# A change to a kernel

A Trainium2 kernel in Tile. Each change is traced through the code before it is run; then its result is given, and at the end why.

## The inputs

From the reference program:

~~~python
kernel_name = 'mk_adaln_ffn_d1_seqx_r4_4a0a41'
~~~

The reference program's inputs, by name, type and shape:

~~~text
x: float32 [2, 1024, 256]
cond_1024: float32 [2, 256]
L0_cond_Wx: float32 [256, 256]
L0_cond_Wh: float32 [256, 256]
L0_cond_b: float32 [256]
L0_ffn_gate_w: float32 [8, 256]
L0_ffn_wg: float32 [8, 1024, 256]
L0_ffn_wu: float32 [8, 1024, 256]
L0_ffn_wd: float32 [8, 256, 1024]
~~~

## The kernel

This version passes the check below.

~~~python
from contextlib import ExitStack
import concourse.bass as bass
import concourse.tile as tile
from concourse import mybir
from concourse.bass import ds
from concourse._compat import with_exitstack
F32 = mybir.dt.float32
F32R = mybir.dt.float32r
F16 = mybir.dt.float16
I32 = mybir.dt.int32
U32 = mybir.dt.uint32
AF = mybir.ActivationFunctionType
ALU = mybir.AluOpType
AX = mybir.AxisListType
PSUM = bass.MemoryType.PSUM
DRAM = bass.MemoryType.DRAM
P = 128
D = 256
NT = 2048
L = 16
R = 16
E = 8
FF = 1024
NIC = FF // P
SPE = NT // P
MT = 4
CAPS = (632, 608, 520, 472, 464, 464)
FIRST = 2
FIRST_CAP = 504
TAIL = 2
ROW = D + E
S0 = 8
S16 = 28
GROUPS = (5, 3, 5, 3)
NA = 8
ET = 2
TOL = 2.0**-18
BIG = 1.5 * 2.0**23 * P
class Pools:
    pass
class InOrder:
    def __init__(self, tc, engine):
        self.tc, self.engine = tc, engine
    def __getattr__(self, name):
        f = getattr(self.engine, name)
        return lambda *a, **k: self.tc.keep_in_program_order(f(*a, **k))
@with_exitstack
def rnn_moe(ctx, tc, xT, xrows, h0T, Wx, Wh, b, gw, W, out):
    nc = tc.nc
    pe = tc.keep_in_program_order
    vec, act, pool = (InOrder(tc, e) for e in (nc.vector, nc.scalar, nc.gpsimd))
    cst = ctx.enter_context(tc.tile_pool(name="cst", bufs=1))
    dram = ctx.enter_context(tc.tile_pool(name="dram", bufs=1, space=DRAM))
    ov = ctx.enter_context(tc.tile_pool(name="ov", bufs=1))
    wctx = ctx.enter_context(ExitStack())
    rows_d = dram.tile([NT, ROW], F32, name="rows_d")
    landed = dram.tile([1, E], F32, name="landed")
    ig = cst.tile([P, 2, P + E], F32, name="ig")
    ident = cst.tile([P, P], F32, name="ident")
    iota_i = cst.tile([P, P], I32, name="iota_i")
    iota_f = cst.tile([P, P], F32, name="iota_f")
    part_i = cst.tile([P, R], I32, name="part_i")
    tokp1 = cst.tile([P, R], F32, name="tokp1")
    tok16 = cst.tile([P, R, 2], F16, name="tok16")
    iota16 = cst.tile([P, P], F16, name="iota16")
    reach = [-(-sum(GROUPS[: g + 1]) // 2) * 2 for g in range(len(GROUPS))]
    count16 = [iota16 if n == SPE else cst.tile([P, E * n], F16, name=f"count{n}") for n in reach]
    trash = cst.tile([P, E * SPE // MT, MT], F32, name="trash").rearrange("p a b -> p (a b)")
    trash_i = cst.tile([P, E * SPE // MT, MT], I32, name="trash_i")
    upper = cst.tile([P, P], F16, name="upper")
    ones16 = cst.tile([P, P], F16, name="ones16")
    base = cst.tile([P, E], F16, name="base")
    keyc = cst.tile([P, E], F32, name="keyc")
    most = cst.tile([P, E, SPE], F32, name="most")
    nc.gpsimd.iota(iota_i, pattern=[[1, P]], base=0, channel_multiplier=0)
    nc.gpsimd.iota(part_i, pattern=[[P, R]], base=1, channel_multiplier=1)
    nc.gpsimd.iota(trash_i, pattern=[[0, E * SPE // MT], [P, MT]], base=NT + 1, channel_multiplier=1)
    def constants(part):
        if part == 0:
            vec.tensor_copy(iota_f, iota_i)
            vec.tensor_copy(tokp1, part_i)
            vec.tensor_scalar(ident, iota_f, 1.0, tokp1[:, 0:1], ALU.add, ALU.is_equal)
        elif part == 1:
            vec.tensor_scalar(upper, iota_f, 1.0, tokp1[:, 0:1], ALU.add, ALU.is_gt)
            vec.tensor_copy(ig[:, 0, 0:P], ident)
            vec.tensor_copy(ig[:, 1, E : P + E], ident)
            vec.tensor_copy(iota16, iota_f)
            for n, t in zip(reach, count16):
                if n < SPE:
                    vec.tensor_copy(t.rearrange("p (e j) -> p e j", e=E), iota_f.rearrange("p (e j) -> p e j", e=E)[:, :, 0:n])
            vec.tensor_copy(tok16, tokp1.unsqueeze(2).to_broadcast([P, R, 2]))
        elif part == 2:
            vec.tensor_copy(trash, trash_i.rearrange("p a b -> p (a b)"))
            vec.memset(ones16, 1.0)
            vec.tensor_scalar(base, iota_f[:, 0:E], float(SPE), None, ALU.mult)
        else:
            vec.tensor_scalar(keyc, iota_f[:, 0:E], FIRST - 0.5, 2.0**17, ALU.is_lt, ALU.mult)
            vec.scalar_tensor_tensor(keyc, iota_f[:, 0:E], float(8 * P * SPE + 1), keyc, ALU.mult, ALU.add)
    def thresholds():
        pool.tensor_scalar(most, iota_f[:, 0:SPE].unsqueeze(1).to_broadcast([P, E, SPE]), float(P), None, ALU.mult)
        caps = CAPS + (FIRST_CAP,) * FIRST
        for cap in dict.fromkeys(caps):
            k, n, full = caps.index(cap), caps.count(cap), cap // P
            pool.memset(most[:, k : k + n, 0:full], 2.0**20)
            if cap % P:
                pool.memset(most[:, k : k + n, full : full + 1], float(cap))
    pl = Pools()
    def open_pools(c):
        pl.wpool = c.enter_context(tc.tile_pool(name="wpool", bufs=2))
        pl.rawp = c.enter_context(tc.tile_pool(name="rawp", bufs=3))
        pl.hidp = c.enter_context(tc.tile_pool(name="hidp", bufs=4))
        pl.gp = c.enter_context(tc.tile_pool(name="gp", bufs=13))
        pl.pgu = c.enter_context(tc.tile_pool(name="pgu", bufs=4, space=PSUM))
        pl.ptp = c.enter_context(tc.tile_pool(name="ptp", bufs=2, space=PSUM))
        pl.py = c.enter_context(tc.tile_pool(name="py", bufs=1, space=PSUM))
    def open_late_pools(c):
        pl.yp = c.enter_context(tc.tile_pool(name="yp", bufs=4))
        pl.exp_ = c.enter_context(tc.tile_pool(name="extra", bufs=2))
    open_pools(wctx)
    rt = wctx.enter_context(tc.tile_pool(name="rt", bufs=2))
    def pgu_tile():
        return pl.pgu.tile([P, 512], F32, name="pgu_t", tag="pgu")
    def ptr_tile():
        return pl.ptp.tile([P, 512], F32, name="ptr", tag="ptr")
    def y_tile(i):
        return pl.py.tile([P, 512], F32, name=f"yb{i}")
    def raw_tile():
        return pl.rawp.tile([P, 2048], F32, name="raw", tag="raw")
    def split_tiles():
        t = {}
        for nm in ("gu_g", "gu_u"):
            t[nm] = [pl.wpool.tile([P, 2, FF], F32R, name=f"{nm}{i}", tag=f"{nm}{i}") for i in range(2)]
        t["d"] = [pl.wpool.tile([P, NIC, D], F32R, name=f"wd{i}", tag=f"wd{i}") for i in range(2)]
        return t
    def flat(t):
        return t.rearrange("p a c -> p (a c)")
    NAMES = ("gu_g", "gu_u", "d")
    def split_piece(t, raws, n):
        c, o = n // 2, n % 2 * 1024
        hi, lo = (flat(v)[:, o : o + 1024] for v in t[NAMES[c]])
        raw = raws[c][:, o : o + 1024]
        act.copy(hi, raw)
        return lambda: vec.tensor_tensor(lo, raw, hi.bitcast(F32), ALU.subtract)
    inv = cst.tile([P, P], F32, name="inv")
    gidx = cst.tile([P, P], I32, name="gidx")
    sidx = cst.tile([P, P], I32, name="sidx")
    flags = cst.tile([P, 3], F32, name="flags")
    flags_i = cst.tile([P, 3], I32, name="flags_i")
    inv_e = cst.tile([P, ET], F32, name="inv_e")
    def gather_index(gi, v):
        vec.tensor_scalar(gi, v, -1.0, 0.0, ALU.add, ALU.max)
    def scatter_index(si, v, e_):
        vec.scalar_tensor_tensor(e_, v, 0.0, trash[:, 0 : v.shape[1]], ALU.is_equal, ALU.mult)
        vec.scalar_tensor_tensor(si, v, -1.0, e_, ALU.add, ALU.add)
    early = split_tiles()
    hall = [flat(t).bitcast(F32).rearrange("p (r c) -> p r c", r=R) for t in early["gu_g"]]
    xs = [flat(t).bitcast(F32) for t in early["gu_u"]]
    spare = [flat(t) for t in early["d"]]
    w_first = split_tiles()
    pl.xp = wctx.enter_context(tc.tile_pool(name="xp", bufs=2))
    def token_parts(pool, n):
        return [pool.tile([P, 2, n * P], F32R, name=f"{nm}{n}") for nm in ("xhi", "xlo")]
    def transpose_tokens(x, tiles, which, ks, pt=None):
        n = len(ks) * len(which) * P
        pt = ptr_tile()[:, 0:n] if pt is None else pt[:, 0:n]
        pt = pt.rearrange("p (k i c) -> p k i c", k=len(ks), i=len(which))
        for m, k in enumerate(ks):
            for j, i in enumerate(which):
                pe(nc.tensor.transpose(pt[:, m, j, :], tiles[i][:, k * (P + E) : k * (P + E) + P], ident))
        c = slice(which[0] * P, (which[-1] + 1) * P)
        kk = slice(ks[0], ks[-1] + 1)
        pf = pt.rearrange("p k i c -> p k (i c)")
        hi, lo = (t[:, kk, c] for t in x)
        act.copy(hi, pf)
        vec.tensor_tensor(lo, pf, hi.bitcast(F32), ALU.subtract)
    c1 = wctx.enter_context(ExitStack())
    rp = c1.enter_context(tc.tile_pool(name="rp", bufs=1))
    hp = c1.enter_context(tc.tile_pool(name="hp", bufs=3))
    wx = rp.tile([P, 2, D], F32, name="wx")
    wh = rp.tile([P, 2, D], F32, name="wh")
    bs = rp.tile([P, 2], F32, name="bs")
    h0 = rp.tile([P, 2, 2], F32, name="h0")
    zl = cst.tile([P, P], F32, name="zl")
    warm = rt.tile([P, 1], F32, name="warm")
    z16 = cst.tile([P, 512], F16, name="z16")
    vec.memset(zl, 0.0)
    pool.memset(z16, 0.0)
    def load_x(eng, a, c):
        for k in range(2):
            eng.dma_start(xs[k][:, a:c], xT[k * P : (k + 1) * P, a:c])
    nc.sync.dma_start(wx, Wx.rearrange("(k p) h -> p k h", p=P))
    load_x(act, 1024, 1280)
    nc.sync.dma_start(bs, b.rearrange("(j p) -> p j", p=P))
    act.activation(warm, zl[:, 0:1], AF.Silu)
    for c in range(4):
        constants(c)
    load_x(nc.sync, 1280, 1536)
    nc.sync.dma_start(h0, h0T.rearrange("(k p) b -> p k b", p=P))
    nc.sync.dma_start(wh, Wh.rearrange("(k p) h -> p k h", p=P))
    for a, c in ((1536, 2048), (0, 512), (512, 1024)):
        load_x(nc.sync, a, c)
    gwv = gw.rearrange("(k p) e -> p k e", p=P)
    nc.sync.dma_start(ig[:, 0, P : P + E], gwv[:, 0, :])
    nc.sync.dma_start(ig[:, 1, 0:E], gwv[:, 1, :])
    def start_output():
        nc.sync.dma_start(out[0:NT, :], xrows)
        nc.sync.dma_start(out[NT : NT + MT * P, :], xrows[0 : MT * P, :])
    wh16 = rp.tile([P, 2, D], F16, name="wh16")
    wxs = [rp.tile([P, 2, D], F32R, name=f"wx{i}") for i in range(2)]
    xparts = [
        [spare[0][:, o + i * 512 : o + (i + 1) * 512].rearrange("p (k t) -> p k t", k=2) for i in range(2)]
        for o in (0, 1024)
    ]
    xw = [
        pl.hidp.tile([P, 512], F32R, name=nm, tag=nm).bitcast(F32).rearrange("p (j i t) -> p j i t", j=2, i=2)
        for nm in ("hh", "hl")
        for _ in range(4)
    ]
    acc = [[pgu_tile()[:, 0:P] for j in range(2)] for a in range(2)]
    pos_ps = y_tile(0)[:, 0 : (max(GROUPS) + 1) * E].rearrange("p (i e) -> p i e", e=E)
    inv_ps = y_tile(1)[:, 0:P]
    def fl(t):
        return t.rearrange("p b q -> p (b q)")
    def bq(t):
        return t.rearrange("p (b q) -> p b q", b=2)
    for _ in range(2):
        for a in range(2):
            for j in range(2):
                pe(nc.tensor.matmul(acc[a][j], lhsT=zl, rhs=zl, start=True, stop=True, skip_group_check=True))
    order = [(S0 // 2 + m) % (R // 2) for m in range(R // 2)]
    def x_first(i):
        r = S0 + i
        pt = ptr_tile()[:, 0 : 2 * P].rearrange("p (j t) -> p j t", j=2)
        for j in range(2):
            for k in range(2):
                pe(nc.tensor.matmul(pt[:, j, :], lhsT=wx[:, k, j * P : (j + 1) * P], rhs=xs[k][:, r * P : (r + 1) * P], start=(k == 0), stop=(k == 1)))
        vec.tensor_tensor(xw[r // 2][:, :, i, :], pt, bs.unsqueeze(2).to_broadcast([P, 2, P]), ALU.add)
    def x_split(n, k, eng, low=pool):
        m = order[n]
        hi, lo = (t[:, k, :] for t in xparts[n % 2])
        x = xs[k][:, m * 2 * P : (m + 1) * 2 * P]
        (act.copy if eng is act else eng.tensor_copy)(hi, x)
        low.tensor_tensor(lo, x, hi.bitcast(F32), ALU.subtract)
    def x_product(n, j):
        m = order[n]
        pt = ptr_tile()[:, 0 : 2 * P]
        ops = [(wxs[a][:, k, j * P : (j + 1) * P], xparts[n % 2][c][:, k, :]) for k in range(2) for a, c in ((0, 0), (1, 0), (0, 1))]
        for i, (l, r) in enumerate(ops):
            pe(nc.tensor.matmul(pt, lhsT=l, rhs=r, start=(i == 0), stop=(i == len(ops) - 1)))
        return pt
    def x_store(n, j, pt):
        vec.tensor_scalar(xw[order[n]][:, j].rearrange("p i t -> p (i t)"), pt, bs[:, j : j + 1], None, ALU.add)
    def seed(s, fresh=None):
        sh = 3 - s // L
        r = s % L
        for j in range(2):
            to = bq(acc[s % 2][j])[:, :, sh:64]
            if j == 1 and fresh is not None:
                vec.tensor_scalar(to, bq(fresh[:, r % 2 * P : (r % 2 + 1) * P])[:, :, 0 : 64 - sh], bs[:, j : j + 1], None, ALU.add)
            else:
                copy = act.copy if j == 1 and s >= 50 else vec.tensor_copy
                copy(to, bq(xw[r // 2][:, j, r % 2, :])[:, :, 0 : 64 - sh])
    early_tiles, late_tiles = [], []
    NO = len(CAPS)
    NS = -(-max(CAPS) // P)
    valid = ov.tile([P, E, SPE], F32, name="valid")
    key = ov.tile([P, E], F32, name="key")
    cnt = ov.tile([P, E], F32, name="cnt")
    ohk = ov.tile([P, E, E], F32, name="ohk")
    place = ov.tile([P, E, E], F32, name="place")
    rk = ov.tile([P, E], F32, name="rk")
    eid = ov.tile([P, E], F32, name="eid")
    eid_i = ov.tile([P, E], I32, name="eid_i")
    slot5 = ov.tile([P, NO, NS, E], F32, name="slot5")
    slots = ov.tile([P, NO * NS], F32, name="slots")
    gi5 = ov.tile([P, NO * NS], I32, name="gi5")
    si5 = ov.tile([P, NO * NS], I32, name="si5")
    gap = ov.tile([P, 1], F32, name="gap")
    tie = ov.tile([P, R], F32, name="tie")
    eq = ov.tile([P, NO * NS], F32, name="eq")
    sel = ov.tile([P, R, E], F16, name="sel")
    hot_space = spare[1].bitcast(F16)
    groups = []
    for g, n in enumerate(GROUPS):
        r0 = sum(GROUPS[:g])
        gr = {"r0": r0, "n": n, "count": count16[g], "reach": reach[g]}
        o = r0 // NA * GROUPS[1] * ROW if g % 2 else 0
        gr["rows"] = xs[g % 2][:, o : o + n * ROW].rearrange("p (i c) -> p i c", c=ROW)
        o = g % 2 * 2 * GROUPS[2] * (P + E * reach[2])
        gr["am"] = hot_space[:, o : o + 2 * n * P].rearrange("p (i m) -> p i m", m=P)
        o += 2 * n * P
        gr["bv"] = hot_space[:, o : o + 2 * n * E * reach[g]].rearrange("p (i m) -> p i m", m=E * reach[g])
        groups.append(gr)
    def route_tile(gr, r, before_copy=lambda: None):
        i = r - gr["r0"]
        if i == 0:
            gr["mx"] = rt.tile([P, gr["n"], 8], F32, name="mx")
        pt = ptr_tile()[:, 0:ROW]
        for k in range(2):
            pe(nc.tensor.matmul(pt[:, k * P : (k + 1) * P + E], lhsT=hall[k][:, r, :], rhs=ig[:, k, :], start=(k == 0), stop=(k == 1), skip_group_check=True))
        before_copy()
        act.copy(gr["rows"][:, i, :], pt)
    def route_max(gr, r):
        i = r - gr["r0"]
        vec.max(gr["mx"][:, i, :], gr["rows"][:, i, P : P + E])
    def route_choice(gr):
        n = gr["n"]
        gr["oh"] = oh = rt.tile([P, n, 2, E], F32, name="oh")
        vec.tensor_tensor(
            oh,
            gr["rows"][:, :, P : P + E].unsqueeze(2).to_broadcast([P, n, 2, E]),
            gr["mx"][:, :, 0:2].unsqueeze(3).to_broadcast([P, n, 2, E]),
            ALU.is_equal,
        )
        vec.tensor_tensor(sel[:, gr["r0"] : gr["r0"] + n, :], oh[:, :, 0, :], oh[:, :, 1, :], ALU.max)
        gr["dl"] = dl = rt.tile([P, n], F32, name="dl")
        vec.tensor_tensor(dl, gr["mx"][:, :, 1], gr["mx"][:, :, 0], ALU.subtract)
        eq2 = rt.tile([P, n, 2], F32, name="eq2")
        vec.tensor_tensor(eq2, gr["mx"][:, :, 0:2], gr["mx"][:, :, 1:3], ALU.is_equal)
        bad = tie[:, gr["r0"] : gr["r0"] + n]
        vec.tensor_reduce(bad, eq2, AX.X, ALU.max)
        gr["big"] = big = rt.tile([P, n], F32, name="big")
        vec.tensor_scalar(big, bad, 256.0 * P, BIG, ALU.mult, ALU.add)
    def rows_out(gr, cs):
        a, b = gr["r0"] * P, (gr["r0"] + gr["n"]) * P
        for o, e in cs:
            pe(nc.sync.dma_start(rows_d[a:b, o:e].rearrange("(i p) c -> p i c", p=P), gr["rows"][:, :, o:e]))
    def route_weight(gr):
        gr["th"] = rt.tile([P, gr["n"]], F32, name="th")
        act.activation(gr["th"], gr["dl"], AF.Tanh, scale=0.5)
    def route_position(gr):
        n, r0 = gr["n"], gr["r0"]
        w = n + 1
        ops = [(ones16, base.unsqueeze(1).to_broadcast([P, w, E]), pos_ps[:, 0:w, :]), (upper, sel[:, r0 : r0 + n, :], pos_ps[:, 0:n, :])]
        for r in range(r0 + n):
            m = max(0, r - r0 + 1)
            ops.append((ones16, sel[:, r : r + 1, :].to_broadcast([P, w - m, E]), pos_ps[:, m:w, :]))
        for m, (l, x, o) in enumerate(ops):
            pe(nc.tensor.matmul(
                o.rearrange("p i e -> p (i e)"), lhsT=l, rhs=x,
                start=(m == 0), stop=(m == len(ops) - 1), skip_group_check=True))
    def route_code(gr):
        n = gr["n"]
        rows = route_rows(gr)
        tmp = rt.tile([P, n, 2, E], F32, name="tmp")
        next(rows)
        vec.tensor_tensor(tmp, gr["oh"], pos_ps[:, 0:n, :].unsqueeze(2).to_broadcast([P, n, 2, E]), ALU.mult)
        code = rt.tile([P, n, 2], F32, name="code")
        next(rows, None)
        vec.tensor_reduce(code, tmp, AX.X, ALU.add)
        vv = rt.tile([P, n, 2], F32, name="vv")
        vec.scalar_tensor_tensor(vv, code, 0.5 - P / 2, gr["big"].unsqueeze(2).to_broadcast([P, n, 2]), ALU.add, ALU.add)
        gr["v"] = v = rt.tile([P, 2 * n, 2], F16, name="v")
        twice = lambda t: t.rearrange("p i c -> p (i c)").unsqueeze(2).to_broadcast([P, 2 * n, 2])
        vec.tensor_scalar(v, twice(vv), -BIG, 1.0 / P, ALU.add, ALU.mult)
        gr["m"] = m = rt.tile([P, 2 * n, 2], F16, name="m")
        vec.scalar_tensor_tensor(m, v, -float(P), twice(code), ALU.mult, ALU.add)
    def early_gap():
        vec.tensor_scalar(gap, pos_ps[:, GROUPS[1], 0:1], -1.0 / P, float(ET), ALU.mult, ALU.add)
        vec.tensor_scalar(base[:, 0:1], gap, 0.0, None, ALU.max)
    def route_onehot(gr, part):
        n = gr["n"]
        if part == 1:
            sh = [P, n, E * gr["reach"], 2]
            bv = gr["bv"].rearrange("p (i c) (m t) -> p i (c m) t", c=2, t=2)
            vec.tensor_tensor(bv, bv, tok16[:, gr["r0"] : gr["r0"] + n, :].unsqueeze(2).to_broadcast(sh), ALU.mult)
            return
        hot, x, count = ((gr["bv"], gr["v"], gr["count"]), None, (gr["am"], gr["m"], iota16))[part]
        sh = [P, 2 * n, count.shape[1] // 2, 2]
        count = count.rearrange("p (m t) -> p m t", t=2).unsqueeze(1).to_broadcast(sh)
        vec.tensor_tensor(hot.rearrange("p i (m t) -> p i m t", t=2), count, x.unsqueeze(2).to_broadcast(sh), ALU.is_equal)
    def route_slots(gr, i):
        for c in range(2):
            first = gr["r0"] + i == 0 and c == 0
            last = gr["r0"] + i == R - 1 and c == 1
            to = inv_ps.rearrange("p (e j) -> p e j", e=E)[:, :, 0 : gr["reach"]]
            bv = gr["bv"][:, 2 * i + c, :].rearrange("p (e j) -> p e j", e=E)
            pe(nc.tensor.matmul(to, lhsT=gr["am"][:, 2 * i + c, :], rhs=bv, start=first, stop=last, skip_group_check=True))
    def route_rows(gr):
        n, th = gr["n"], gr["th"]
        pr = rt.tile([P, n, 2], F32, name="pr")
        vec.tensor_scalar(pr[:, :, 0], th, -0.5, 0.5, ALU.mult, ALU.add)
        yield
        vec.tensor_scalar(pr[:, :, 1], th, 0.5, 0.5, ALU.mult, ALU.add)
        ohp = rt.tile([P, n, 2, E], F32, name="ohp")
        pool.tensor_tensor(ohp, gr["oh"], pr.unsqueeze(3).to_broadcast([P, n, 2, E]), ALU.mult)
        pool.tensor_tensor(gr["rows"][:, :, P : P + E], ohp[:, :, 0, :], ohp[:, :, 1, :], ALU.add)
    def gather(idx, rows=rows_d):
        xg = pl.gp.tile([P, ROW], F32, name="xg")
        nc.gpsimd.indirect_dma_start(
            out=xg, out_offset=None, in_=rows[:, :],
            in_offset=bass.IndirectOffsetOnAxis(ap=idx, axis=0),
        )
        return xg
    def scatter(idx, y):
        return nc.gpsimd.indirect_dma_start(
            out=out[:, :], out_offset=bass.IndirectOffsetOnAxis(ap=idx, axis=0),
            in_=y, in_offset=None, compute_op=ALU.add,
        )
    def early_slots():
        gather_index(gidx[:, 0:ET], inv_ps[:, 0:ET])
        vec.tensor_copy(inv_e, inv_ps[:, 0:ET])
        eq_e = rt.tile([P, ET], F32, name="eq_e")
        scatter_index(sidx[:, 0:ET], inv_e, eq_e)
        early_tiles.extend(gather(gidx[:, i : i + 1], rows_d[0 : NA * P, :]) for i in range(ET))
        pe(nc.sync.dma_start(landed, early_tiles[-1][0:1, 0:E]))
    x4 = token_parts(pl.xp, MT)
    def early_turn(i):
        transpose_tokens(x4, early_tiles, [i], [0, 1], pgu_tile())
    def all_slots():
        n = SPE * (FIRST - 1) + MT
        gather_index(gidx[:, ET:n], inv_ps[:, ET:n])
        vec.tensor_copy(inv, inv_ps)
        late_tiles.extend(gather(gidx[:, i : i + 1]) for i in range(ET, MT))
        vec.scalar_tensor_tensor(key, pos_ps[:, GROUPS[-1], :], 8.0, keyc, ALU.mult, ALU.subtract)
        vec.scalar_tensor_tensor(cnt, iota_f[:, 0:E], -float(P * SPE), pos_ps[:, GROUPS[-1], :], ALU.mult, ALU.add)
        scatter_index(sidx[:, ET:n], inv[:, ET:n], eq[:, 0 : n - ET])
    def expert_order():
        row = lambda t: t.unsqueeze(1).to_broadcast([P, E, E])
        col = lambda t: t.unsqueeze(2).to_broadcast([P, E, E])
        vec.tensor_tensor(place, row(key), col(key), ALU.is_gt)
        vec.tensor_reduce(rk, place, AX.X, ALU.add)
        vec.tensor_tensor(ohk, row(rk), col(iota_f[:, 0:E]), ALU.is_equal)
        yield
        vec.tensor_tensor(place, ohk, row(iota_f[:, 0:E]), ALU.mult)
        vec.tensor_reduce(eid, place, AX.X, ALU.add)
        vec.tensor_copy(eid_i, eid)
        yield
        vec.tensor_tensor(place, ohk, row(cnt), ALU.mult)
        vec.tensor_reduce(cnt, place, AX.X, ALU.add)
        vec.tensor_tensor(valid, cnt.unsqueeze(2).to_broadcast([P, E, SPE]), most, ALU.is_gt)
        yield
        sh = [P, NO, NS, E]
        of = inv.rearrange("p (e j) -> p j e", e=E)[:, 0:NS, :]
        vec.tensor_tensor(slot5, of.unsqueeze(1).to_broadcast(sh), ohk[:, 0:NO, :].unsqueeze(2).to_broadcast(sh), ALU.mult)
        vec.tensor_reduce(slots.rearrange("p (k j) -> p k j", k=NO), slot5, AX.X, ALU.add)
        yield
        sv = slots.rearrange("p (k j) -> p k j", k=NO)
        vec.scalar_tensor_tensor(sv, valid[:, 0:NO, 0:NS], 0.0, sv, ALU.is_equal, ALU.mult)
        gather_index(gi5, slots)
        scatter_index(si5, slots, eq)
        yield
        vec.tensor_reduce(flags[:, 1:2], valid, AX.XY, ALU.add)
    first_raws = [{}, {}]
    def first_load(e, c):
        first_raws[e][c] = raw_tile()
        nc.sync.dma_start(first_raws[e][c], W[e][:, c * 2048 : (c + 1) * 2048])
    def first_weights(c, o):
        hi, lo = (flat(v) for v in w_first[NAMES[c]])
        raw = first_raws[0][c]
        cc = slice(o, o + 512)
        if c == 0:
            pool.tensor_copy(hi[:, cc], raw[:, cc])
        else:
            act.copy(hi[:, cc], raw[:, cc])
        (pool if c == 0 else vec).tensor_tensor(lo[:, cc], raw[:, cc], hi[:, cc].bitcast(F32), ALU.subtract)
    df = ov.tile([P, 2, 2, 63], F32, name="df")
    def chunk_starts():
        for k in range(2):
            vec.tensor_tensor(df[:, k], inj[47][0][:, k, :, 1:64], bq(hall[k][:, L - 1, :])[:, :, 0:63], ALU.subtract)
    todo = {}
    def at(step, f, *args):
        todo.setdefault(step, []).append(lambda: f(*args))
    def run(step):
        for t in sorted(t for t in todo if t <= step):
            for f in todo.pop(t):
                f()
    for c in range(3):
        at(16 + c, first_load, 0, c)
        at(36 + 4 * c, first_load, 1, c)
        for o in range(4):
            at((22, 29, 37)[c] + 2 * o, first_weights, c, 512 * o)
    at(28, start_output)
    at(40, thresholds)
    maxima = {r: r + 49.5 for r in range(R)}
    maxima.update({5: 55, 8: 58, 9: 59, 10: 60, 11: 61, 13: 62.3, 14: 63.2, 15: 64.13})
    for g, gr in enumerate(groups):
        for r in range(gr["r0"], gr["r0"] + gr["n"]):
            at(r + 49, route_tile, gr, r, *((lambda: early_turn(1),) if r == 14 else ()))
            at(maxima[r], route_max, gr, r)
    def group(g, choice, weight, position, code, hot, slots):
        gr = groups[g]
        at(choice, route_choice, gr)
        at(weight, route_weight, gr)
        at(choice + 0.01, rows_out, gr, ((0, P), (P + E, ROW)))
        at(position, route_position, gr)
        at(code, route_code, gr)
        at(code, rows_out, gr, ((P, P + E),))
        for part, t in enumerate(hot):
            at(t, route_onehot, gr, part)
        for i in range(gr["n"]):
            at(slots, route_slots, gr, i)
    group(0, 53.5, 53.6, 54.5, 54.5, (54.6, 56.2, 57.9), 59.5)
    group(1, 56.5, 56.7, 57, 57, (57.1, 57.1, 58), 59.9)
    at(58.1, early_gap)
    at(59.9, early_slots)
    group(2, 61.5, 61.6, 62, 62, (62.4, 64.135, 64.2), 66.6)
    at(62.5, early_turn, 0)
    group(3, 64.13, 64.14, 65.12, 65.13, (65.2, 66.2, 67.2), 68.15)
    at(68.15, all_slots)
    at(71.2, chunk_starts)
    inj = {}
    for s, q in ((15, 2), (31, 1), (47, 0)):
        t = (rp if q else ov).tile([P, 2, 2, 64], F16 if s + 1 < S16 else F32, name=f"inj{s}")
        inj[s] = (t, q)
        if q:
            nc.gpsimd.memset(t[:, :, :, 0:q], 0.0)
        for k in range(2):
            nc.gpsimd.tensor_copy(t[:, k, :, q], h0[:, k, :])
    vec.tensor_copy(flat(wxs[0]), flat(wx))
    vec.tensor_tensor(flat(wxs[1]), flat(wx), flat(wxs[0]).bitcast(F32), ALU.subtract)
    for k in range(2):
        x_split(1, k, act, (vec, pool)[k])
    x_first(0)
    vec.tensor_copy(wh16, wh)
    x_first(1)
    seed(S0 + 1)
    x_store(1, 0, x_product(1, 0))
    prev = None
    for s in range(S0, 64):
        if s > S0:
            blocks = [(0, 0), (1, 0), (0, 1), (1, 1)] if s % 2 == 0 else [(0, 0), (0, 1), (1, 0), (1, 1)]
            w = wh16 if s < S16 else wh
            for i, (j, k) in enumerate(blocks):
                if i == 2:
                    run(s - 0.5)
                pe(nc.tensor.matmul(acc[s % 2][j], lhsT=w[:, k, j * P : (j + 1) * P], rhs=prev[k], start=False, stop=True, skip_group_check=True))
        n, late = (s - S0 + 3) // 2, None
        if n < R // 2:
            pt = x_product(n, (s - S0 + 3) % 2)
            if s % 2 == 0:
                late = n, 1, pt
            else:
                x_store(n, 0, pt)
        elif s < S16:
            pt = ptr_tile()
            for _ in range(2):
                pe(nc.tensor.matmul(pt, lhsT=z16[:, 0:P], rhs=z16, start=True, stop=True))
        q0 = 0
        if s in inj:
            t, q = inj[s]
            q0 = q + 1
            dst = [t[:, k] for k in range(2)]
        elif s >= 48:
            dst = [bq(hall[k][:, s - 48, :]) for k in range(2)]
        else:
            half = s + 1 < S16
            t = hp.tile([P, 2, 2, 64], F16 if half else F32, name="h16" if half else "h32")
            dst = [t[:, k] for k in range(2)]
        if s == S0:
            q0 = 3 - s // L
            pool.memset(t[:, :, :, 0:q0], 0.0)
        for j in range(2):
            x = bq(xw[s // 2][:, j, s % 2, :])[:, :, 0 : 64 - q0] if s == S0 else bq(acc[s % 2][j])[:, :, q0:64]
            act.activation(dst[j][:, :, q0:64], x, AF.Tanh)
        prev = [fl(d) for d in dst]
        if s + 2 < 64:
            seed(s + 2, late and late[2])
        if late:
            x_store(*late)
        if s == S0:
            for k in range(2):
                x_split(2, k, act)
        n = (s - S0 + 6) // 2
        if n < R // 2:
            x_split(n, (s - S0) % 2, act)
        run(s)
    c1.close()
    okm = ov.tile([P, 1], F32, name="okm")
    okh = ov.tile([P, 1], F16, name="okh")
    def starts_flag(ps):
        pe(nc.tensor.matmul(ps, lhsT=ones16, rhs=okh, start=True, stop=True))
        vec.tensor_scalar(flags[:, 0:1], ps, P - 0.5, None, ALU.is_lt)
        vec.tensor_tensor(flags[:, 2:3], flags[:, 0:1], flags[:, 1:2], ALU.add)
        vec.tensor_copy(flags_i, flags)
    def starts_check():
        vec.tensor_tensor(df, df, df, ALU.mult)
        vec.tensor_scalar(df, df, TOL * TOL, None, ALU.is_le)
        vec.tensor_reduce(okm, df, AX.XYZ, ALU.min)
        vec.tensor_reduce(tie[:, 0:1], tie, AX.X, ALU.max)
        vec.scalar_tensor_tensor(okh, tie[:, 0:1], 0.0, okm, ALU.is_equal, ALU.mult)
    def loop_tile(pool, rank, kth):
        hit = pool.tile([P, E, SPE], F32, name="hit")
        ht = pool.tile([P, SPE], F32, name="ht")
        hk = pool.tile([P, E], F32, name="hk")
        he = pool.tile([P, E, E], F32, name="he")
        oh = pool.tile([P, E], F32, name="ooh")
        oe = pool.tile([P, 1], F32, name="oe")
        oe_i = pool.tile([P, 1], I32, name="oe_i")
        oinv = pool.tile([P, 1], F32, name="oinv")
        oeq = pool.tile([P, 1], F32, name="oeq")
        gi = pool.tile([P, 1], I32, name="ogidx")
        si = pool.tile([P, 1], I32, name="osidx")
        vec.scalar_tensor_tensor(hit, rank, kth, valid, ALU.is_equal, ALU.mult)
        vec.tensor_reduce(hk, hit, AX.X, ALU.add)
        vec.tensor_reduce(ht, hit.rearrange("p k j -> p j k"), AX.X, ALU.add)
        vec.tensor_tensor(he, ohk, hk.unsqueeze(2).to_broadcast([P, E, E]), ALU.mult)
        vec.tensor_reduce(oh, he.rearrange("p k e -> p e k"), AX.X, ALU.add)
        vec.tensor_tensor(hk, oh, iota_f[:, 0:E], ALU.mult)
        vec.tensor_reduce(oe, hk, AX.X, ALU.add)
        vec.tensor_copy(oe_i, oe)
        vec.tensor_tensor(hit, inv.rearrange("p (e j) -> p e j", e=E), oh.unsqueeze(2).to_broadcast([P, E, SPE]), ALU.mult)
        vec.tensor_tensor(hit, hit, ht.unsqueeze(1).to_broadcast([P, E, SPE]), ALU.mult)
        vec.tensor_reduce(oinv, hit, AX.XY, ALU.add)
        gather_index(gi, oinv)
        scatter_index(si, oinv, oeq)
        return gi, si, oe_i, oh
    with ExitStack() as c2:
        open_late_pools(c2)
        def products(lhs_rhs, pt=None, terms=((0, 0), (1, 0), (0, 1)), first=True):
            if pt is None:
                pt = pgu_tile()
            for i, j in terms:
                for n, (a, b) in enumerate(lhs_rhs):
                    pe(nc.tensor.matmul(
                        pt, lhsT=a[i], rhs=b[j],
                        start=(first and i + j + n == 0), stop=(j == 1 and n == len(lhs_rhs) - 1), skip_group_check=True))
            return pt
        def gated(pg, pu, between=lambda: None):
            g = pl.hidp.tile([P, 512], F32, name="g", bufs=2)[:, 0 : pg.shape[1]]
            act.activation(g, pg, AF.Silu)
            vec.tensor_tensor(g, g, pu, ALU.mult)
            between()
            return g
        def halves(src, space=None):
            n = src.shape[1]
            if space is None:
                hh = pl.hidp.tile([P, 512], F32R, name="hh")
                hl = pl.hidp.tile([P, 512], F32R, name="hl")[:, 0:n] if 2 * n > 512 else hh[:, n : 2 * n]
            else:
                hh, hl = space[:, 0:512], space[:, 512 : 512 + n]
            hh = hh[:, 0:n]
            act.copy(hh, src)
            vec.tensor_tensor(hl, src, hh.bitcast(F32), ALU.subtract)
            return hh, hl
        def pick(ts, k, c):
            return [t[:, k, c] for t in ts]
        class Job:
            def __init__(j, e=None, k=None, ids=None):
                j.e, j.k, j.ids = e, k, ids
                j.w, j.raws = None, {}
            def load(j, c):
                if c == 0:
                    if j.e is not None:
                        j.src = W[j.e]
                    else:
                        e = nc.values_load(j.ids, engines=[mybir.EngineType.SP], min_val=0, max_val=E - 1)
                        j.src = W[ds(e, 1)].rearrange("a p c -> p (a c)")
                j.raws[c] = raw_tile()
                nc.sync.dma_start(j.raws[c], j.src[:, c * 2048 : (c + 1) * 2048])
            def piece(j, n, after=None):
                if n == 0:
                    j.w = split_tiles()
                low = split_piece(j.w, j.raws, n)
                def rest():
                    low()
                    if after is not None and n % 2 == 1:
                        after.load(n // 2)
                return rest
        class Unit:
            def __init__(u, job, t0=0, cols=0, tiles=None, tab=None):
                u.job, u.tab, u.main = job, tab, cols > 0
                u.tiles = [] if tiles is None else tiles
                u.t0, u.cols, u.nt = t0, cols or P, max(1, -(-cols // P))
                u.width = [min(P, u.cols - i * P) for i in range(u.nt)]
                u.steps = NIC if u.main else 2
                u.hid, u.x, u.added = {}, None, []
                u.banks = lambda: [y_tile(i) for i in range(1 if u.nt <= 2 else 2)]
            def gather(u):
                if u.main:
                    e, k = u.job.e, u.job.k
                    o, gi, si = (e * SPE, gidx, sidx) if k is None else (k * NS, gi5, si5)
                    sl = [slice(o + i, o + i + 1) for i in range(u.t0, u.t0 + u.nt)]
                    u.idx = [si[:, c] for c in sl]
                    if not u.tiles:
                        u.tiles.extend(gather(gi[:, c]) for c in sl)
                    if k is None:
                        u.comb = [t[:, P + e : P + e + 1] for t in u.tiles]
                    return
                gi, si = u.tab[:2]
                u.idx = [si]
                u.tiles = [gather(gi)]
            def weigh(u, oh):
                t = pl.exp_.tile([P, MT, E], F32, name="cmt")
                for i, x in enumerate(u.tiles):
                    pe(nc.vector.tensor_tensor(t[:, i, :], x[:, P : P + E], oh, ALU.mult))
                cm = pl.exp_.tile([P, MT], F32, name="cm")
                pe(nc.vector.tensor_reduce(cm[:, 0 : u.nt], t[:, 0 : u.nt, :], AX.X, ALU.add))
                u.comb = [cm[:, i : i + 1] for i in range(u.nt)]
            def turn(u):
                if u.x is None:
                    u.x = token_parts(pl.xp, MT) if u.main else token_parts(pl.exp_, 1)
                if u.nt == 2:
                    transpose_tokens(u.x, u.tiles, range(2), [0, 1])
                elif u.nt == 1:
                    transpose_tokens(u.x, u.tiles, [0], [0, 1])
                else:
                    for k in range(2):
                        transpose_tokens(u.x, u.tiles, range(u.nt), [k])
                if not u.main:
                    u.weigh(u.tab[3])
                elif u.job.k is not None:
                    u.weigh(ohk[:, u.job.k, :])
            def front(u, s, between=lambda: None):
                w, x = u.job.w, u.x
                if u.main:
                    c = slice(s * P, (s + 1) * P)
                    n = u.cols
                    if 2 * n <= 512:
                        t = pgu_tile()
                        pt = [t[:, 0:n], t[:, n : 2 * n]]
                    else:
                        pt = [pgu_tile()[:, 0:n] for _ in range(2)]
                    pairs = [[(pick(w[nm], k, c), pick(x, k, slice(0, n))) for k in range(2)] for nm in NAMES[:2]]
                    if u is units[0] and s == 0:
                        for ab, p in zip(pairs, pt):
                            products(ab, p, ((0, 0), (1, 0)), ab is pairs[0])
                        between()
                        for ab, p in zip(pairs, pt):
                            products(ab, p, ((0, 1),))
                        pg, pu = pt
                    else:
                        pg = products(pairs[0], pt[0])
                        between()
                        pu = products(pairs[1], pt[1])
                else:
                    c = slice(s * 512, (s + 1) * 512)
                    a = slice(0, P)
                    pg, pu = (products([(pick(x, k, a), pick(w[nm], k, c)) for k in range(2)]) for nm in NAMES[:2])
                u.hid[s] = pg, pu
            def gate(u, s, between=lambda: None):
                u.hid[s] = gated(*u.hid[s], between)
                if u.main:
                    space = None
                    if u is units[-1] and s >= TAIL + 2:
                        if s % 2 == 0:
                            u.space = pl.rawp.tile([P, 2048], F32R, name="hid", tag="raw")
                        space = u.space[:, s % 2 * 1024 : (s % 2 + 1) * 1024]
                    u.hid[s] = halves(u.hid[s], space)
            def middle(u, s):
                if not u.main:
                    pt = ptr_tile()
                    for i in range(4):
                        c = slice(i * P, (i + 1) * P)
                        pe(nc.tensor.transpose(pt[:, c], u.hid[s][:, c], ident))
                    u.hid[s] = halves(pt)
            def back(u, s, which=range(4), before_rows=lambda: None):
                if s == 0:
                    ys = [t.rearrange("p (m d) -> p m d", d=D) for t in u.banks()]
                    per = -(-u.nt // len(ys))
                    u.y = [(ys[i // per][:, i % per, :], i % per == 0) for i in range(u.nt)]
                h = u.hid[s]
                wd = u.job.w["d"]
                for i in range(u.nt if u.main else 4):
                    if i not in which:
                        continue
                    ic, m = (s, i) if u.main else (4 * s + i, 0)
                    yt, first = u.y[m]
                    w = u.width[m]
                    for n, (a, b) in enumerate(((0, 0), (0, 1), (1, 0))):
                        pe(nc.tensor.matmul(
                            yt[0:w, :], lhsT=h[a][:, i * P : i * P + w], rhs=wd[b][:, ic, :],
                            start=(ic == 0 and first and n == 0), stop=(ic == NIC - 1 and n == 2), skip_group_check=True))
                if s == u.steps - 1:
                    before_rows()
                    for i in range(u.nt):
                        if i not in which:
                            continue
                        w = u.width[i]
                        y = pl.yp.tile([P, D], F32, name="y")[0:w, :]
                        act.activation(y, u.y[i][0][0:w, :], AF.Copy, scale=u.comb[i][0:w, :])
                        ins = scatter(u.idx[i][0:w, :], y).ins
                        for o in u.added:
                            tc.declare_no_dep(ins, o, reason="a unit's tiles add to different rows")
                        u.added.append(ins)
        jobs = [Job(e=e) for e in range(FIRST)] + [Job(k=k, ids=eid_i[0:1, k : k + 1]) for k in range(NO)]
        units = [Unit(jobs[0], cols=ET * P, tiles=early_tiles), Unit(jobs[0], t0=ET, cols=FIRST_CAP - ET * P, tiles=late_tiles)]
        units[0].gather()
        units[0].banks = lambda: [pgu_tile()]
        jobs[0].w = w_first
        jobs[1].raws = first_raws[1]
        for i in range(2):
            units[i].x = [t[:, :, i * ET * P : (i + 1) * ET * P] for t in x4]
        units.append(Unit(jobs[1], cols=FIRST_CAP))
        for k, cap in enumerate(CAPS):
            cut = 2 * P if cap > MT * P else 0
            if cut:
                units.append(Unit(jobs[FIRST + k], cols=cut))
            units.append(Unit(jobs[FIRST + k], t0=cut // P, cols=cap - cut))
        units[-1].banks = lambda: [y_tile(0), ptr_tile(), y_tile(1), ptr_tile()]
        steps = [(i, s) for i, u in enumerate(units) for s in range(u.steps)]
        split_at = {}
        for j in range(len(jobs) - 1):
            two = sum(u.job is jobs[j] for u in units) > 1
            for n, m in enumerate((2, 3, 4, 6, 7) if not two else (9, 10, 11, 12, 14) if j == 0 else (3, 4, 7, 10, 12, 15)):
                split_at[j, m] = j + 1, n
            if j == 0 or not two:
                split_at[j + 1, 0] = j + 1, 5
        order_ops = expert_order()
        at(64 + 7.1, units[1].turn)
        run(64)
        for n in range(len(steps)):
            i, s = steps[n]
            u = units[i]
            j = jobs.index(u.job)
            m = s + (NIC if i and units[i - 1].job is u.job else 0)
            u.front(s, lambda: run(64 + n + 0.1))
            run(64 + n + 0.15)
            low = []
            def beside():
                run(64 + n + 0.2)
                if (j, m) in split_at:
                    to, p = split_at.pop((j, m))
                    low.append(jobs[to].piece(p, jobs[to + 1] if to + 1 < len(jobs) else None))
            u.gate(s, beside)
            for f in low:
                f()
            run(64 + n + 0.3)
            if n == 17:
                starts_check()
            elif n == 20:
                next(order_ops, None)
                starts_flag(ptr_tile()[:, 0:1])
            if n == 4:
                units[1].gather()
                units[2].gather()
            if i > 0 and s == 5 and i + 1 < len(units):
                units[i + 1].turn()
            for _ in range({5: 1, 6: 1, 8: 2, 9: 1}.get(n, 0)):
                next(order_ops)
            if i > 0 and s == 2 and i + 2 < len(units):
                units[i + 2].gather()
            if 2 <= n < len(steps) - NIC + TAIL + 2:
                v, t = units[steps[n - 2][0]], steps[n - 2][1]
                v.back(t)
            run(64 + n + 0.6)
        assert not split_at
        for t, some in ((0, range(TAIL, NIC - 1)), (1, range(TAIL, NIC - 3)), (0, (NIC - 1,)), (1, range(NIC - 3, NIC))):
            for i in some:
                u.back(i, (t,))
        special = []
        flag = lambda: special.append(nc.values_load(flags_i[0:1, 2:3], min_val=0, max_val=E * SPE + 1))
        for t in range(2, MT):
            for i in range(TAIL, NIC):
                u.back(i, (t,), *((flag,) if (t, i) == (MT - 1, NIC - 1) else ()))
    wctx.close()
    with tc.If(special[0] > 0):
        more = nc.values_load(flags_i[0:1, 1:2], min_val=0, max_val=E * SPE)
        with tc.If(more > 0), ExitStack() as c3:
            open_pools(c3)
            open_late_pools(c3)
            kc = pl.exp_.tile([P, 1], F32, name="kc", bufs=1)
            rank = pl.exp_.tile([P, E, SPE], F32, name="rank", bufs=1)
            nc.vector.memset(kc, 0.0)
            nc.vector.memset(most, 1.0)
            nc.vector.tensor_tensor_scan(flat(rank), flat(most), flat(valid), 0.0, ALU.mult, ALU.add)
            with tc.For_i(0, more, 1):
                nc.vector.tensor_scalar(kc, kc, 1.0, None, ALU.add)
                tab = loop_tile(pl.exp_, rank, kc)
                job = Job(ids=tab[2][0:1, 0:1])
                u = Unit(job, tab=tab)
                u.gather()
                for c in range(3):
                    job.load(c)
                for n in range(6):
                    job.piece(n)()
                u.turn()
                for s in range(2):
                    u.front(s)
                    u.gate(s)
                for s in range(2):
                    u.middle(s)
                    u.back(s)
        redo = nc.values_load(flags_i[0:1, 0:1], min_val=0, max_val=1)
        with tc.If(redo > 0):
            stepwise(tc, xT, xrows, h0T, Wx, Wh, b, W, out, ig, iota_f)
@with_exitstack
def stepwise(ctx, tc, xT, xrows, h0T, Wx, Wh, b, W, out, ig, iota_f):
    nc = tc.nc
    fp = ctx.enter_context(tc.tile_pool(name="fp", bufs=1))
    fw = ctx.enter_context(tc.tile_pool(name="fw", bufs=2))
    pa = ctx.enter_context(tc.tile_pool(name="pa", bufs=2, space=PSUM))
    xs = fp.tile([P, 2, NT], F32, name="fxs")
    wx = fp.tile([P, 2, D], F32, name="fwx")
    wh = fp.tile([P, 2, D], F32, name="fwh")
    bs = fp.tile([P, 2], F32, name="fbs")
    xw = fp.tile([P, 2, R, 2, 64], F32, name="fxw")
    hall = fp.tile([P, 2, R, 2, 64], F32, name="fhall")
    hs = fp.tile([P, 2, R, 2], F32, name="fhs")
    yacc = fp.tile([P, R, D], F32, name="fyacc")
    nc.sync.dma_start(xs, xT.rearrange("(k p) t -> p k t", p=P))
    nc.sync.dma_start(wx, Wx.rearrange("(k p) h -> p k h", p=P))
    nc.sync.dma_start(wh, Wh.rearrange("(k p) h -> p k h", p=P))
    nc.sync.dma_start(bs, b.rearrange("(j p) -> p j", p=P))
    nc.sync.dma_start(hs[:, :, R - 1, :], h0T.rearrange("(k p) b -> p k b", p=P))
    nc.sync.dma_start(yacc, xrows.rearrange("(r p) d -> p r d", p=P))
    for j in range(2):
        for g in range(4):
            pt = pa.tile([P, 512], F32, name="fpt")
            for k in range(2):
                nc.tensor.matmul(pt, lhsT=wx[:, k, j * P : (j + 1) * P], rhs=xs[:, k, g * 512 : (g + 1) * 512], start=(k == 0), stop=(k == 1))
            nc.vector.tensor_scalar(xw[:, j, 4 * g : 4 * g + 4].rearrange("p r b q -> p (r b q)"), pt, bs[:, j : j + 1], None, ALU.add)
    with tc.For_i(0, 64, 1) as q:
        xq = fw.tile([P, 2, R, 2], F32, name="fxq")
        nc.vector.tensor_copy(xq, xw[:, :, :, :, ds(q, 1)].rearrange("p j r b o -> p j r (b o)"))
        for r in range(R):
            pt = pa.tile([P, 2, 2], F32, name="fph")
            for j in range(2):
                for k in range(2):
                    nc.tensor.matmul(pt[:, j, :], lhsT=wh[:, k, j * P : (j + 1) * P], rhs=hs[:, k, (r - 1) % R, :], start=(k == 0), stop=(k == 1))
            pre = fw.tile([P, 2, 2], F32, name="fpre")
            nc.vector.tensor_tensor(pre, pt, xq[:, :, r, :], ALU.add)
            nc.scalar.activation(hs[:, :, r, :], pre, AF.Tanh)
        nc.vector.tensor_copy(hall[:, :, :, :, ds(q, 1)].rearrange("p j r b o -> p j r (b o)"), hs)
    hv = hall.rearrange("p k r b q -> p k (r b q)")
    comb = fp.tile([P, R, E], F32, name="fcomb")
    for r in range(R):
        lg = fw.tile([P, E], F32, name="flg")
        pt = pa.tile([P, E], F32, name="fpl")
        for k in range(2):
            nc.tensor.matmul(pt, lhsT=hv[:, k, r * P : (r + 1) * P], rhs=ig[:, k, (1 - k) * P : (1 - k) * P + E], start=(k == 0), stop=(k == 1))
        nc.vector.tensor_copy(lg, pt)
        mx = fw.tile([P, 8], F32, name="fmx")
        mi = fw.tile([P, 8], U32, name="fmi")
        mif = fw.tile([P, 2], F32, name="fmif")
        nc.vector.max(mx, lg)
        nc.vector.max_index(mi, mx, lg)
        nc.vector.tensor_copy(mif, mi[:, 0:2])
        pr = fw.tile([P, 4], F32, name="fpr")
        nc.vector.tensor_tensor(pr[:, 2:3], mx[:, 1:2], mx[:, 0:1], ALU.subtract)
        nc.scalar.activation(pr[:, 3:4], pr[:, 2:3], AF.Exp)
        nc.vector.tensor_scalar(pr[:, 2:3], pr[:, 3:4], 1.0, None, ALU.add)
        nc.vector.reciprocal(pr[:, 0:1], pr[:, 2:3])
        nc.vector.tensor_tensor(pr[:, 1:2], pr[:, 3:4], pr[:, 0:1], ALU.mult)
        oh = fw.tile([P, 2, E], F32, name="foh")
        for c in range(2):
            nc.vector.tensor_scalar(oh[:, c, :], iota_f[:, 0:E], mif[:, c : c + 1], pr[:, c : c + 1], ALU.is_equal, ALU.mult)
        nc.vector.tensor_tensor(comb[:, r, :], oh[:, 0, :], oh[:, 1, :], ALU.add)
    ec = fp.tile([P, 1], F32, name="fec")
    nc.vector.memset(ec, -1.0)
    with tc.For_i(0, E, 1) as e:
        w = fp.tile([P, 3 * NT], F32, name="fw_e")
        nc.sync.dma_start(w, W[ds(e, 1)].rearrange("a p c -> p (a c)"))
        nc.vector.tensor_scalar(ec, ec, 1.0, None, ALU.add)
        ohe = fw.tile([P, E], F32, name="fohe")
        nc.vector.tensor_scalar(ohe, iota_f[:, 0:E], ec, None, ALU.is_equal)
        cw = fw.tile([P, R, E], F32, name="fcw")
        nc.vector.tensor_tensor(cw, comb, ohe.unsqueeze(1).to_broadcast([P, R, E]), ALU.mult)
        ce = fw.tile([P, R], F32, name="fce")
        nc.vector.tensor_reduce(ce, cw, AX.X, ALU.add)
        for g in range(4):
            hid = fw.tile([P, NIC, 512], F32, name="fhid")
            for ic in range(NIC):
                gu = []
                for m in range(2):
                    pt = pa.tile([P, 512], F32, name="fpt")
                    for k in range(2):
                        o = m * 2 * FF + k * FF + ic * P
                        nc.tensor.matmul(pt, lhsT=w[:, o : o + P], rhs=hv[:, k, g * 512 : (g + 1) * 512], start=(k == 0), stop=(k == 1))
                    gu.append(pt)
                nc.scalar.activation(hid[:, ic, :], gu[0], AF.Silu)
                nc.vector.tensor_tensor(hid[:, ic, :], hid[:, ic, :], gu[1], ALU.mult)
            for i in range(4):
                r = 4 * g + i
                pt = pa.tile([P, D], F32, name="fpy")
                for ic in range(NIC):
                    o = 4 * FF + ic * D
                    nc.tensor.matmul(pt, lhsT=hid[:, ic, i * P : (i + 1) * P], rhs=w[:, o : o + D], start=(ic == 0), stop=(ic == NIC - 1))
                nc.vector.scalar_tensor_tensor(yacc[:, r, :], pt, ce[:, r : r + 1], yacc[:, r, :], ALU.mult, ALU.add)
    nc.sync.dma_start(out[0:NT, :].rearrange("(r p) d -> p r d", p=P), yacc)
_INS = ["xT", "xrows", "h0T", "Wx", "Wh", "b", "gw", "W"]
def kernel(x, cond_1024, L0_cond_Wx, L0_cond_Wh, L0_cond_b, L0_ffn_gate_w, L0_ffn_wg, L0_ffn_wu, L0_ffn_wd):
    import numpy as _np
    import concourse.bacc as _bacc
    import concourse.tile as _tile
    from concourse import mybir as _mybir
    from concourse.bass_utils import run_bass_kernel_spmd as _run
    x = _np.asarray(x)
    xr = x.reshape(2, 64, L, D)
    up = lambda w: _np.asarray(w).reshape(E, FF, 2, P).transpose(0, 3, 2, 1).reshape(E, P, 2 * FF)
    dn = _np.asarray(L0_ffn_wd).reshape(E, D, NIC, P).transpose(0, 3, 2, 1).reshape(E, P, NIC * D)
    ins = {
        "xT": xr.transpose(3, 2, 0, 1).reshape(D, NT),
        "xrows": xr.transpose(2, 0, 1, 3).reshape(NT, D),
        "h0T": _np.asarray(cond_1024).T,
        "Wx": L0_cond_Wx,
        "Wh": L0_cond_Wh,
        "b": L0_cond_b,
        "gw": _np.asarray(L0_ffn_gate_w).T,
        "W": _np.concatenate([up(L0_ffn_wg), up(L0_ffn_wu), dn], axis=2),
    }
    nc = _bacc.Bacc("TRN2", target_bir_lowering=False, num_devices=1)
    arrays, args = {}, []
    for name in _INS:
        a = _np.ascontiguousarray(ins[name])
        arrays[f"in_{name}_dram"] = a
        args.append(nc.dram_tensor(f"in_{name}_dram", a.shape, _mybir.dt.from_np(a.dtype), kind="ExternalInput").ap())
    out = nc.dram_tensor("out_0_dram", (NT + MT * P, D), _mybir.dt.float32, kind="ExternalOutput").ap()
    with _tile.TileContext(nc) as tc:
        rnn_moe(tc, *args, out)
    r = _run(nc, [arrays], core_ids=[0])
    got = r.results[0]["out_0_dram"][:NT]
    return _np.ascontiguousarray(got.reshape(L, 2, 64, D).transpose(1, 2, 0, 3).reshape(2, 1024, D))
~~~

## The check

Each version is built for the chip and then run in the instruction-level simulator with its race detector on. The run must end, and the outputs must be finite and agree with the reference within bounds. A version can fail by a data race, a semaphore race, a deadlock, NaN or inf, wrong values, a read of memory that it has not written, or a refusal by the build. The simulator fills memory that was never written with NaN and refuses most reads of bytes that still belong to an earlier tile. Tile gives a tile its slot at its first write; tiles of one tag take their slots in the order in which the code first writes them, while other ready work may be reordered; a deadlock over slots is found when the kernel is built.

## Change 1, to the kernel above

~~~diff
--- before.py
+++ after.py
@@ -498,7 +498,7 @@
     at(62.5, early_turn, 0)
     group(3, 64.13, 64.14, 65.12, 65.13, (65.2, 66.2, 67.2), 68.15)
     at(68.15, all_slots)
-    at(71.2, chunk_starts)
+    at(73.6, chunk_starts)
     inj = {}
     for s, q in ((15, 2), (31, 1), (47, 0)):
         t = (rp if q else ov).tile([P, 2, 2, 64], F16 if s + 1 < S16 else F32, name=f"inj{s}")
@@ -826,7 +826,7 @@
                 units[2].gather()
             if i > 0 and s == 5 and i + 1 < len(units):
                 units[i + 1].turn()
-            for _ in range({5: 1, 6: 1, 8: 2, 9: 1}.get(n, 0)):
+            for _ in range({5: 1, 6: 1, 8: 1, 9: 1, 10: 1}.get(n, 0)):
                 next(order_ops)
             if i > 0 and s == 2 and i + 2 < len(units):
                 units[i + 2].gather()
~~~

### Trace

1. The diff by hunks.
   - Hunk 1: `at(71.2, chunk_starts)` becomes `at(73.6, chunk_starts)`. It moves two Vector subtractions that read `inj[47][0]` (pool `ov`) and `hall[k]` (wpool tags `gu_g0`, `gu_g1`) and write `df`.
   - Hunk 2: the counts of `next(order_ops)` go from {5:1, 6:1, 8:2, 9:1} to {5:1, 6:1, 8:1, 9:1, 10:1}. It touches `slot5`, `slots`, `gi5`, `si5`, `eq`.

2. When hunk 1 executes. In the step loop `run(64 + n + x)` is called with x = 0.1, 0.15, 0.2, 0.3, 0.6. Before the change, 71.2 is due at n = 7, in `run(64 + n + 0.2)` inside `beside`. Now 73.6 is due at n = 9, in the closing `run(64 + n + 0.6)`. Should the float sum 64+9+0.6 miss by a rounding, the call slips to n = 10, later still.

3. What `hall` is. `hall = [flat(t).bitcast(F32)... for t in early["gu_g"]]`: the two tiles of the first `split_tiles()`, tags `gu_g0` and `gu_g1`, in `wpool` with `bufs=2`. The second set is `w_first = split_tiles()`, the weights of job 0. The two sets fill both slots of each tag. Question: when does a third set first write, and is that before n = 9's last `run`?

4. The third set. `piece` runs `if n == 0: j.w = split_tiles()`. For j = 0, units 0 and 1 share job 0, so `two` is true and the pieces are at m = (9, 10, 11, 12, 14). Unit 0 takes n = 0..7 with m = 0..7; unit 1 takes n = 8..15 with m = s + 8. So (0, 9) is n = 9, i = 1, s = 1. There `u.gate(s, beside)` calls `jobs[1].piece(0, ...)`, which issues `act.copy(hi, raw)` into the new `gu_g0`, columns 0..1023. Then `for f in low: f()` issues `vec.tensor_tensor(lo, raw, hi.bitcast(F32), ALU.subtract)`, writing the new `gu_g1`. Only after that does `run(73.6)` trace `chunk_starts`.

5. Does the copy have a slot at that point? The new `gu_g0` needs the slot of `early["gu_g"][0]` or of `w_first["gu_g"][0]`. A tile is released after all its accessors, and the accessors of `early["gu_g"][0]` now include the k = 0 subtraction of `chunk_starts`. `vec` is an `InOrder` wrapper, so that subtraction is kept behind the `low` subtraction of step 4. `low` reads the new `hi`, hence follows `act.copy(hi, raw)`. The chain is: copy waits for the release of early `gu_g0`; the release waits for `chunk_starts`; `chunk_starts` waits on Vector program order for `low`; `low` waits for the copy. That is a cycle. The new `gu_g1` gives another, as `low` itself needs the slot that the k = 1 subtraction holds.

6. Could the other slot break the cycle? `w_first` `gu_g0` is read by `u.front` of unit 1 up to s = 7, n = 15. Those matmuls use `pgu` tiles (4 slots), which recycle only after the Scalar and Vector work of later gates, kept in program order behind the blocked copy and `low`. So this slot is not freed either. Reordering cannot help: `act` and `vec` are both pinned.

7. Position in the earlier code, for contrast. At n = 7 `chunk_starts` preceded the first third-set write at n = 9 on Vector, so the early slot could be released. The change crosses exactly that point.

8. Hunk 2. Five `next` calls remain: n = 5 makes `ohk`, n = 6 `eid_i`, n = 8 `valid`, n = 9 `slots`, n = 10 `gi5`/`si5`. First reader of `gi5`: `units[3].gather()` at i = 1, s = 2, that is n = 10, and this statement stands after the `next` loop in the same pass, so the writes are traced first. `eid_i` is read by `jobs[2].load(0)`, issued by the `rest` of piece 1 at n = 10, after n = 6. The last part, `flags[:, 1:2]`, still comes at n = 20 before `starts_flag`. This hunk closes clean.

9. Readers of `df`: `starts_check()` at n = 17 follows n = 9 or 10, and `inj[47]` is in `ov`, never recycled. No fault there.

10. Weighing. Hunk 2 is harmless. Hunk 1 leaves a read of the early `gu_g` tiles behind the Vector instruction that depends on their successors' first writes. The wait is circular on every schedule, so the build should report a deadlock over the `gu_g0`/`gu_g1` slots before anything is simulated.

Verdict before the run: it deadlocks (chance of passing: 3 in 100).

### Result

The version deadlocked.

~~~text
DeadlockException: Deadlock detected!
Tile raw_1617 (needed by I-1618, InstDMACopy from kernel.py::650) is waiting for a slot of tag 'raw' (without tag= or offset=, a tile's tag is its name) of pool 'rawp' (bufs=3); all of that tag's slots are held by raw_692, raw_734, raw_789.
Tile gu_g0_1555 (needed by I-1561, InstTensorCopy from kernel.py::46) is waiting for a slot of tag 'gu_g0' (without tag= or offset=, a tile's tag is its name) of pool 'wpool' (bufs=2); all of that tag's slots are held by gu_g0_116, gu_g0_122.
If the tiles on a line above must be live at the same time, raise bufs= for their tag or give some of them another tag.
  line 999, in kernel: with _tile.TileContext(nc) as tc:
~~~

## Trying a fix

Steps 4 and 5 found this fault. The waiting gu_g0_1555 is the third set's tile, its first writer I-1561 the copy; gu_g0_116 is the early tile and gu_g0_122 that of w_first. The waiting raw_1617 is likely a downstream victim. chunk_starts must precede piece 0 at n = 9.

~~~diff
--- before.py
+++ after.py
@@ -499,5 +499,5 @@
     group(3, 64.13, 64.14, 65.12, 65.13, (65.2, 66.2, 67.2), 68.15)
     at(68.15, all_slots)
-    at(73.6, chunk_starts)
+    at(72.6, chunk_starts)
     inj = {}
     for s, q in ((15, 2), (31, 1), (47, 0)):
~~~

At 72.6 the subtractions are traced in the closing run of n = 8, or by a rounding slip in the first run of n = 9. Both precede piece 0, so Vector finishes reading the early pair before the third set needs it. They stay later than the original 71.2, and hunk 2 stays whole, with gi5 written before units[3].gather. The remaining risk is a fault that the deadlock hid; none is visible in the printed code. Chance of passing: 93 in 100.

The patched version passed the check.

The pass confirms that the circular wait is gone with hunk 2 still in place; hunk 2 was not run alone, and the patched version was not run on a chip. The patch cures the fault. It gives up a part of the delay: 72.6 instead of 73.6. By the code, `at(73.0, chunk_starts)` would also come before piece 0 at n = 9; that was not run.

## Why change 1 failed

A tile's slot returns only after its last accessor, so an accessor must not stand, in a pinned engine's order, behind work that waits, directly or through another engine, for that slot to pass to a later tile. The rule comes from the tile release, `InOrder` and `bufs=2`. Before the change, `at(71.2, chunk_starts)` put both subtractions at n = 7, ahead of piece 0 at n = 9.

On a chip. The build stops while the instructions are being ordered, so no program exists and nothing reaches a chip.

The trace in hindsight. Steps 4 to 6 decided it and hold. The message shows the blocked write of the new `gu_g0` and the two tiles that hold its slots; the way back through `chunk_starts` and `low`, and the `gu_g1` cycle in step 5, are read from the code.

Step 8's finding on the `order_ops` counts agrees with the pass of the patched version, which keeps them, though no run tested them alone.

To carry over. When an access to a slot-recycled tile, by its own name or through a view, is moved later, check that it does not stand, in its engine's pinned order, behind the first write of the tile that needs its slot, nor behind work on that engine that waits for that write.
